# A change to a kernel

A Trainium2 kernel in Tile. Each change is traced through the code before it is run; then its result is given, and at the end why.

## The inputs

From the reference program:

~~~python
kernel_name = 'mk_gnn_resnorm_d1_gnn_r8_62d724'
~~~

The reference program's inputs, by name, type and shape:

~~~text
x: float32 [8192, 256]
src: int32 [131072]
dst: int32 [131072]
edge_attr_64: float32 [131072, 64]
L0_gnn_w_e: float32 [64, 256]
L0_gnn_b_e: float32 [256]
L0_gnn_w1: float32 [256, 256]
L0_gnn_b1: float32 [256]
L0_gnn_w2: float32 [256, 256]
L0_gnn_b2: float32 [256]
L0_gnn_bn1_g: float32 [256]
L0_gnn_bn1_b: float32 [256]
L0_gnn_in_w: float32 [768, 256]
L0_gnn_in_b: float32 [768]
L0_gnn_out_w: float32 [256, 256]
L0_gnn_out_b: float32 [256]
L0_gnn_bn2_g: float32 [256]
L0_gnn_bn2_b: float32 [256]
L0_gnn_m_w1: float32 [256, 512]
L0_gnn_m_b1: float32 [512]
L0_gnn_m_w2: float32 [512, 256]
L0_gnn_m_b2: float32 [256]
L0_gnn_bn3_g: float32 [256]
L0_gnn_bn3_b: float32 [256]
~~~

## The kernel

This version passes the check below.

~~~python
from contextlib import ExitStack
import concourse.bass as bass
import concourse.tile as tile
from concourse import mybir
from concourse.bass import ds
from concourse.masks import make_identity
from concourse._compat import with_exitstack
FP = mybir.dt.float32
I32 = mybir.dt.int32
AF = mybir.ActivationFunctionType
ALU = mybir.AluOpType
AX = mybir.AxisListType
PSUM = bass.MemoryType.PSUM
DRAM = bass.MemoryType.DRAM
PE = mybir.EngineType.PE
P = 128
N, C, E, ED, H, NPG = 8192, 256, 131072, 64, 4, 32
DH = C // H
KC = C // P
BE = 1024
NB = E // BE
NH = 4
WN = P // NH
TJ = BE // NH // P
TB = NH * TJ
NPB = N // NB
WB = 3 * NPB
CH = 512
NCH = N // CH
BPC = NB // NCH
TN = CH // P
GT = P // NPG
NX = 8
ND = 2
AGG_ROWS = N + 2 * P
TE = 8
RS = 1.0 / (1.0 + 1e-5) ** 0.5
LN_EPS = 1e-5
VECS = ["b1", "b2", "bn1_g", "bn1_b", "in_b", "out_b", "bn2_g", "bn2_b", "m_b1", "m_b2", "bn3_g", "bn3_b"]
@with_exitstack
def gnn_kernel(ctx: ExitStack, tc: tile.TileContext, x, src, dst, edge_attr, w, out):
    nc = tc.nc
    const = ctx.enter_context(tc.tile_pool(name="const", bufs=1))
    dram = ctx.enter_context(tc.tile_pool(name="dram", bufs=1, space=DRAM))
    srcd = const.tile([P, ND * NH, TJ], I32, name="srcd")
    nc.sync.dma_start(srcd, src[0 : ND * BE].rearrange("(g p j) -> p g j", p=P, j=TJ))
    ident = const.tile([P, P], FP, name="ident")
    make_identity(nc, ident)
    iota_n = const.tile([P, WB], FP, name="iota_n")
    nc.gpsimd.iota(iota_n, pattern=[[1, WB]], base=0, channel_multiplier=0, allow_small_or_imprecise_dtypes=True)
    iota_p = const.tile([P, 1], FP, name="iota_p")
    nc.gpsimd.iota(iota_p, pattern=[[0, 1]], base=0, channel_multiplier=1, allow_small_or_imprecise_dtypes=True)
    eps_t = const.tile([P, 1], FP, name="eps_t")
    nc.vector.memset(eps_t, LN_EPS)
    xb = dram.tile([N, C], FP, name="xb")
    agg = dram.tile([AGG_ROWS, C], FP, name="agg")
    srci = const.tile([P, NB, TB], I32, name="srci")
    rel = const.tile([P, NB, TB], FP, name="rel")
    wrow = const.tile([P, NB], FP, name="wrow")
    width = const.tile([1, 1], I32, name="width")
    we = const.tile([P, C], FP, name="we")
    be = const.tile([P, C], FP, name="be")
    w1 = const.tile([P, KC, C], FP, name="w1")
    w2 = const.tile([P, KC, C], FP, name="w2")
    mw1 = const.tile([P, KC, 2 * C], FP, name="mw1")
    mw2 = const.tile([P, 2 * KC, C], FP, name="mw2")
    inT = const.tile([P, KC, 3 * C], FP, name="inT")
    outT = const.tile([P, KC, C], FP, name="outT")
    nrows = sum(w[v].shape[0] // P for v in VECS)
    vec = const.tile([P, nrows], FP, name="vec")
    col = {}
    r = 0
    for v in VECS:
        n = w[v].shape[0] // P
        col[v] = (r, n)
        r += n
    def v_(name, i=0, n=1):
        return vec[:, col[name][0] + i : col[name][0] + i + n]
    bd = const.tile([P, TN, H, GT, NPG], FP, name="bd")
    s1 = const.tile([P, KC], FP, name="s1")
    s2 = const.tile([P, KC], FP, name="s2")
    s3 = const.tile([P, KC], FP, name="s3")
    s12 = const.tile([P, KC], FP, name="s12")
    cA = const.tile([P, KC], FP, name="cA")
    c3 = const.tile([P, KC], FP, name="c3")
    fast = ExitStack()
    epool = fast.enter_context(tc.tile_pool(name="edge", bufs=1))
    npool = fast.enter_context(tc.tile_pool(name="node", bufs=1))
    xs_of = {}
    def gather(b):
        xs = epool.tile([P, NH, TJ, C], FP, name="xs", tag="xs", bufs=5)
        for h in range(NH):
            for j in range(TJ):
                idx = srcd[:, b * NH + h, j : j + 1] if b < ND else srci[:, b, h * TJ + j : h * TJ + j + 1]
                nc.gpsimd.indirect_dma_start(
                    out=xs[:, h, j, :],
                    out_offset=None,
                    in_=x if b < NX else xb[:, :],
                    in_offset=bass.IndirectOffsetOnAxis(ap=idx, axis=0),
                )
        xs_of[b] = xs
    ea_of = {}
    def load_edges(b):
        ea = epool.tile([P, NH, TJ * ED], FP, name="ea", tag="ea", bufs=4)
        nc.sync.dma_start(
            ea, edge_attr[b * BE : (b + 1) * BE, :].rearrange("(h p j) d -> p h (j d)", h=NH, j=TJ)
        )
        ea_of[b] = ea
    gather(0)
    load_edges(0)
    gather(1)
    with tc.tile_pool(name="setup", bufs=1) as sp, tc.tile_pool(name="setup_ps", bufs=4, space=PSUM) as sps:
        srci_r = sp.tile([P, BE], I32, name="srci_r", tag="list", bufs=3)
        dsti_r = sp.tile([P, BE], I32, name="dsti_r", tag="list", bufs=3)
        nc.sync.dma_start(srci_r, src.rearrange("(s e) -> s e", s=NB))
        nc.sync.dma_start(dsti_r, dst.rearrange("(s e) -> s e", s=NB))
        nc.scalar.dma_start(be, w["b_e"][None, :].to_broadcast([P, C]))
        for h in range(2):
            nc.scalar.dma_start(we[h * ED : (h + 1) * ED, :], w["w_e"])
        in_r = sp.tile([P, 3 * KC, C], FP, name="in_r")
        out_r = sp.tile([P, KC, C], FP, name="out_r")
        nc.scalar.dma_start(in_r, w["in_w"].rearrange("(o p) c -> p o c", p=P))
        vec_r = sp.tile([nrows, P], FP, name="vec_r")
        for v in VECS:
            r, n = col[v]
            nc.scalar.dma_start(vec_r[r : r + n, :], w[v].rearrange("(r p) -> r p", p=P))
        nc.scalar.dma_start(out_r, w["out_w"].rearrange("(o p) c -> p o c", p=P))
        nc.scalar.dma_start(w1, w["w1"].rearrange("(k p) m -> p k m", p=P))
        nc.scalar.dma_start(w2, w["w2"].rearrange("(k p) m -> p k m", p=P))
        nc.scalar.dma_start(mw1, w["m_w1"].rearrange("(k p) m -> p k m", p=P))
        nc.scalar.dma_start(mw2, w["m_w2"].rearrange("(k p) m -> p k m", p=P))
        load_edges(1)
        srcf = sp.tile([P, NH, P, TJ], FP, name="srcf", tag="list", bufs=3)
        nc.vector.tensor_copy(srcf.rearrange("s h p j -> s (h p j)"), srci_r)
        dstf = sp.tile([P, NH, P, TJ], FP, name="dstf", tag="list", bufs=3)
        nc.vector.tensor_copy(dstf.rearrange("s h p j -> s (h p j)"), dsti_r)
        for h in range(NH):
            ps = sps.tile([P, TJ, NB], FP, name="ps", tag="ps")
            for j in range(TJ):
                nc.tensor.transpose(ps[:, j, :], srcf[:, h, :, j], ident)
            nc.vector.tensor_copy(srci[:, :, h * TJ : (h + 1) * TJ].rearrange("p s j -> p j s"), ps)
        dst3 = dstf.rearrange("s h p j -> s h (p j)")
        lo = sp.tile([P, NH], FP, name="lo")
        hi = sp.tile([P, NH], FP, name="hi")
        nc.vector.tensor_reduce(lo, dst3, AX.X, ALU.min)
        nc.vector.tensor_reduce(hi, dst3, AX.X, ALU.max)
        nc.vector.tensor_sub(dst3, dst3, lo[:, :, None].to_broadcast([P, NH, BE // NH]))
        for h in range(NH):
            ps = sps.tile([P, TJ, NB], FP, name="ps", tag="ps")
            for j in range(TJ):
                nc.tensor.transpose(ps[:, j, :], dstf[:, h, :, j], ident)
            nc.vector.tensor_copy(rel[:, :, h * TJ : (h + 1) * TJ].rearrange("p s j -> p j s"), ps)
        base = sp.tile([P, 1], FP, name="base")
        nc.vector.tensor_scalar(base, iota_p, float(NPB), float(-NPB), ALU.mult, ALU.add)
        over = sp.tile([P, 3, NH], FP, name="over")
        nc.vector.tensor_sub(over[:, 0, :], hi, lo)
        nc.vector.tensor_scalar(over[:, 0, :], over[:, 0, :], float(WN - 1), None, ALU.subtract)
        nc.vector.tensor_scalar(lo, lo, base, None, ALU.subtract)
        nc.vector.tensor_scalar(over[:, 1, :], lo, -1.0, None, ALU.mult)
        nc.vector.tensor_scalar(over[:, 2, :], hi, base, float(WB - 1), ALU.subtract, ALU.subtract)
        worst = sp.tile([P, 1], FP, name="worst")
        nc.vector.tensor_reduce(worst, over.rearrange("p a h -> p (a h)"), AX.X, ALU.max)
        lo2 = sp.tile([P, NH, WN], FP, name="lo2")
        nc.vector.tensor_copy(lo2, lo[:, :, None].to_broadcast([P, NH, WN]))
        iota_w = sp.tile([P, 1], FP, name="iota_w")
        nc.vector.tensor_copy(iota_w, iota_p)
        for h in range(1, NH):
            step = sp.tile([P, 1], FP, name="step", tag="step", bufs=2)
            nc.vector.tensor_scalar(step, iota_p, float(h * WN), float(-WN), ALU.is_ge, ALU.mult)
            nc.vector.tensor_add(iota_w, iota_w, step)
        ps = sps.tile([P, 2, NB], FP, name="ps", tag="ps")
        nc.tensor.transpose(ps[:, 0, :], lo2.rearrange("p h n -> p (h n)"), ident)
        nc.tensor.transpose(ps[:, 1, :], worst.to_broadcast([P, P]), ident)
        nc.vector.tensor_scalar(wrow, ps[:, 0, :], iota_w, None, ALU.add)
        widthf = sp.tile([1, 1], FP, name="widthf")
        nc.vector.tensor_reduce(widthf, ps[0:1, 1, :], AX.X, ALU.max)
        nc.vector.tensor_scalar(widthf, widthf, 0.0, None, ALU.max)
        nc.vector.tensor_copy(width, widthf)
        nc.vector.memset(bd, 0.0)
        for rows, cols, no in ((in_r, inT, 3 * KC), (out_r, outT, KC)):
            for o in range(no):
                ps = sps.tile([P, KC, P], FP, name="ps", tag="ps")
                for k in range(KC):
                    nc.tensor.transpose(ps[:, k, :], rows[:, o, k * P : (k + 1) * P], ident)
                nc.scalar.copy(cols[:, :, o * P : (o + 1) * P], ps)
        ps = sps.tile([P, nrows], FP, name="ps", tag="ps")
        nc.tensor.transpose(ps, vec_r, ident[:nrows, :nrows])
        nc.vector.tensor_copy(vec, ps)
        for s, g in ((s1, "bn1_g"), (s2, "bn2_g"), (s3, "bn3_g")):
            nc.vector.tensor_scalar(s, v_(g, 0, KC), RS, None, ALU.mult)
        nc.vector.tensor_add(s12, s1, s2)
        t1 = sp.tile([P, KC], FP, name="t1")
        t2 = sp.tile([P, KC], FP, name="t2")
        nc.vector.tensor_mul(t1, s1, v_("b2", 0, KC))
        nc.vector.tensor_mul(t2, s2, v_("out_b", 0, KC))
        nc.vector.tensor_add(t1, t1, v_("bn1_b", 0, KC))
        nc.vector.tensor_add(t2, t2, v_("bn2_b", 0, KC))
        nc.vector.tensor_add(cA, t1, t2)
        t3 = sp.tile([P, KC], FP, name="t3")
        nc.vector.tensor_mul(t3, s3, v_("m_b2", 0, KC))
        nc.vector.tensor_add(c3, t3, v_("bn3_b", 0, KC))
        for c in range(NCH):
            tag = ("h1", "y", "zT", "y")[c % 4]
            xp = npool.tile([P, TN, C], FP, name="xp", tag=tag, bufs=2 if tag == "y" else 1)
            rows = slice(c * CH, (c + 1) * CH)
            nc.sync.dma_start(xp, x[rows, :].rearrange("(p t) c -> p t c", p=P))
            nc.vector.tensor_add(xp, xp, be[:, None, :].to_broadcast([P, TN, C]))
            nc.sync.dma_start(xb[rows, :].rearrange("(p t) c -> p t c", p=P), xp)
    def attention(n0, st, pool, bank):
        xn = st["xn"] = pool.tile([P, TN, C], FP, name="xn", tag="xn", bufs=3)
        nc.sync.dma_start(xn, x[ds(n0, CH), :].rearrange("(t p) c -> p t c", p=P))
        xT = st["xT"] = pool.tile([P, KC, CH], FP, name="xT", tag="xT", bufs=3)
        hA = st["hA"] = pool.tile([P, KC, CH], FP, name="hA", tag="hA", bufs=3)
        for k in range(KC):
            ps = bank()
            for t in range(TN):
                nc.tensor.transpose(ps[:, t * P : (t + 1) * P], xn[:, t, k * P : (k + 1) * P], ident)
            nc.scalar.copy(xT[:, k, :], ps)
            nc.scalar.activation(
                hA[:, k, :], xT[:, k, :], AF.Identity, scale=s12[:, k : k + 1], bias=cA[:, k : k + 1]
            )
        yield 0.9
        qk = pool.tile([P, 2 * KC, CH], FP, name="qk", tag="qk")
        for o in range(2 * KC):
            ps = bank()
            for k in range(KC):
                nc.tensor.matmul(
                    ps, inT[:, k, o * P : (o + 1) * P], xT[:, k, :], start=(k == 0), stop=(k == KC - 1)
                )
            nc.scalar.activation(qk[:, o, :], ps, AF.Identity, bias=v_("in_b", o))
            yield 1.7
        vn = pool.tile([P, TN, C], FP, name="vn", tag="vn")
        for t0 in range(0, TN, 2):
            ps = bank()
            for t in range(t0, t0 + 2):
                for k in range(KC):
                    nc.tensor.matmul(
                        ps[:, (t - t0) * C : (t - t0 + 1) * C],
                        xT[:, k, t * P : (t + 1) * P],
                        inT[:, k, 2 * C :],
                        start=(k == 0),
                        stop=(k == KC - 1),
                    )
            nc.vector.tensor_copy(vn[:, t0 : t0 + 2, :].rearrange("p t c -> p (t c)"), ps)
            yield 1.7
        pr = pool.tile([P, TN, H, NPG], FP, name="pr", tag="pr")
        for hh in range(H // 2):
            two = [bank(), bank()]
            for t in range(TN):
                for s in range(2):
                    a = t * P
                    nc.tensor.matmul(
                        two[s][:, a : a + P],
                        qk[s * DH : (s + 1) * DH, hh, a : a + P],
                        qk[s * DH : (s + 1) * DH, KC + hh, a : a + P],
                        start=True,
                        stop=True,
                    )
            for s in range(2):
                ps4 = two[s].rearrange("p (t k) -> p t k", t=TN)
                for g in range(GT):
                    q = slice(g * NPG, (g + 1) * NPG)
                    nc.scalar.copy(pr[q, :, 2 * hh + s, :], ps4[q, :, q])
            yield 0.9
        prf = pr.rearrange("p t h k -> p (t h k)")
        pr3 = pr.rearrange("p t h k -> p (t h) k")
        mx = pool.tile([P, TN * H], FP, name="mx", tag="mx")
        nc.vector.tensor_reduce(mx, pr3, AX.X, ALU.max)
        nc.vector.tensor_sub(pr3, pr3, mx[:, :, None].to_broadcast([P, TN * H, NPG]))
        nc.scalar.activation(prf, prf, AF.Exp, scale=1.0 / DH**0.5)
        sm = pool.tile([P, TN * H], FP, name="sm", tag="sm")
        nc.vector.tensor_reduce(sm, pr3, AX.X, ALU.add)
        nc.vector.reciprocal(sm, sm)
        nc.vector.tensor_mul(pr3, pr3, sm[:, :, None].to_broadcast([P, TN * H, NPG]))
        for g in range(GT):
            q = slice(g * NPG, (g + 1) * NPG)
            nc.vector.transpose(bd[q, :, :, g, :].rearrange("p t h q -> p (t h) q"), pr3[q])
        yield 0.0
        oT = pool.tile([P, KC, CH], FP, name="oT", tag="oT")
        for k in range(KC):
            ps = bank()
            for t in range(TN):
                for s in range(2):
                    h = 2 * k + s
                    nc.tensor.matmul(
                        ps[s * DH : (s + 1) * DH, t * P : (t + 1) * P],
                        vn[:, t, h * DH : (h + 1) * DH],
                        bd[:, t, h].rearrange("p g q -> p (g q)"),
                        start=True,
                        stop=True,
                    )
            nc.scalar.activation(oT[:, k, :], ps, AF.Identity, bias=v_("in_b", 2 * KC + k))
            yield 0.9
        for o in range(KC):
            ps = bank()
            for k in range(KC):
                nc.tensor.matmul(
                    ps, outT[:, k, o * P : (o + 1) * P], oT[:, k, :], start=(k == 0), stop=(k == KC - 1)
                )
            nc.vector.scalar_tensor_tensor(
                hA[:, o, :], ps, s2[:, o : o + 1], hA[:, o, :], op0=ALU.mult, op1=ALU.add
            )
            yield 1.7
    def dense(n0, st, pool, bank):
        xn, tT, hA = st["xn"], st["xT"], st["hA"]
        def layer(wt, nk, o, act):
            ps = bank()
            for k in range(nk):
                nc.tensor.matmul(
                    ps, wt[:, k, o * P : (o + 1) * P], act[:, k, :], start=(k == 0), stop=(k == nk - 1)
                )
            return ps
        h1 = pool.tile([P, KC, CH], FP, name="h1", tag="h1")
        for o in range(KC):
            nc.scalar.activation(h1[:, o, :], layer(w1, KC, o, tT), AF.Relu, bias=v_("b1", o))
            yield 1.7
        for o in range(KC):
            nc.vector.scalar_tensor_tensor(
                hA[:, o, :], layer(w2, KC, o, h1), s1[:, o : o + 1], hA[:, o, :], op0=ALU.mult, op1=ALU.add
            )
            yield 1.7
        m1 = pool.tile([P, 2 * KC, CH], FP, name="m1", tag="m1")
        for o in range(2 * KC):
            nc.scalar.activation(m1[:, o, :], layer(mw1, KC, o, hA), AF.Relu, bias=v_("m_b1", o))
            yield 1.7
        zT = pool.tile([P, KC, CH], FP, name="zT", tag="zT")
        for o in range(KC):
            nc.scalar.activation(
                zT[:, o, :], hA[:, o, :], AF.Identity, scale=s3[:, o : o + 1], bias=c3[:, o : o + 1]
            )
        for o in range(KC):
            nc.vector.scalar_tensor_tensor(
                zT[:, o, :], layer(mw2, 2 * KC, o, m1), s3[:, o : o + 1], zT[:, o, :], op0=ALU.mult, op1=ALU.add
            )
            yield 3.4
        y = pool.tile([P, TN, C], FP, name="y", tag="y", bufs=2)
        st6 = pool.tile([P, TN, 6], FP, name="st", tag="st")
        mv = pool.tile([P, TN, 2], FP, name="mv", tag="mv")
        for t2 in range(0, TN, 2):
            ps = bank()
            for t in range(2):
                for k in range(KC):
                    nc.tensor.transpose(
                        ps[:, t * C + k * P : t * C + (k + 1) * P],
                        zT[:, k, (t2 + t) * P : (t2 + t + 1) * P],
                        ident,
                    )
            nc.vector.tensor_add(y[:, t2 : t2 + 2, :], ps.rearrange("p (t c) -> p t c", t=2), xn[:, t2 : t2 + 2, :])
        for t in range(TN):
            nc.vector.bn_stats(st6[:, t, :], y[:, t, :])
            nc.vector.bn_aggr(mv[:, t, :], st6[:, t, :])
        rstd = pool.tile([P, TN], FP, name="rstd", tag="rstd")
        nc.scalar.activation(rstd, mv[:, :, 1], AF.Sqrt, bias=eps_t)
        nc.vector.reciprocal(rstd, rstd)
        for t in range(TN):
            nc.vector.tensor_scalar(
                y[:, t, :], y[:, t, :], mv[:, t, 0:1], rstd[:, t : t + 1], ALU.subtract, ALU.mult
            )
        nc.sync.dma_start(out[ds(n0, CH), :].rearrange("(t p) c -> p t c", p=P), y)
        yield 0.9
    pps = fast.enter_context(tc.tile_pool(name="fast_ps", bufs=1, space=PSUM))
    chunk = [{} for _ in range(NCH)]
    def bank():
        return pps.tile([P, CH], FP, name="at", tag="at", bufs=2)
    eaT_of, ws_of, l2_of = {}, {}, {}
    def edge_transpose(b):
        ea = ea_of.pop(b)
        tp = pps.tile([P, TB // 2, P], FP, name="tp", tag="sm", bufs=1)
        for u in range(TB // 2):
            h, jj = divmod(u, TJ // 2)
            nc.tensor.transpose(tp[:, u, :], ea[:, h, jj * P : (jj + 1) * P], ident)
        eaT = epool.tile([P, TB // 2, P], FP, name="eaT", tag="eaT", bufs=2)
        nc.scalar.copy(eaT, tp)
        eaT_of[b] = eaT
    def edge_products(b):
        eaT, xs = eaT_of.pop(b), xs_of[b]
        for h in range(0, NH, 2):
            pe = [pps.tile([P, 2, C], FP, name=f"pe{i}", tag=f"pe{i}", bufs=2) for i in range(2)]
            for u in range(2):
                for i in range(2):
                    rows = slice(i * ED, (i + 1) * ED)
                    nc.tensor.matmul(pe[i][:, u, :], eaT[rows, h + u, :], we[rows, :], start=True, stop=True)
            for i in range(2):
                half = xs[:, h : h + 2, i, :]
                nc.vector.tensor_add(half, pe[i], half)
                if b < NX:
                    nc.vector.tensor_add(half, half, be[:, None, :].to_broadcast([P, 2, C]))
            nc.scalar.activation(xs[:, h : h + 2], xs[:, h : h + 2], AF.Relu)
    def edge_sums(b):
        xs = xs_of.pop(b)
        oh = epool.tile([P, TB, WN], FP, name="oh", tag="oh", bufs=2)
        nc.vector.tensor_tensor(
            oh,
            iota_n[:, None, :WN].to_broadcast([P, TB, WN]),
            rel[:, b, :, None].to_broadcast([P, TB, WN]),
            ALU.is_equal,
        )
        pw = pps.tile([P, C], FP, name="pw", tag="sm", bufs=1)
        for j in range(TJ):
            for h in range(NH):
                nc.tensor.matmul(
                    pw[h * WN : (h + 1) * WN, :], oh[:, h * TJ + j, :], xs[:, h, j, :],
                    start=(j == 0), stop=(j == TJ - 1),
                )
        ws = epool.tile([P, C], FP, name="ws", tag="ws", bufs=2)
        nc.scalar.copy(ws, pw)
        ws_of[b] = ws
    def edge_place(b):
        i, odd = divmod(b, 2)
        ws = ws_of.pop(b)
        oh2 = epool.tile([P, WB], FP, name="oh2", tag="oh2", bufs=2)
        nc.vector.tensor_scalar(oh2, iota_n, wrow[:, b : b + 1], None, ALU.is_equal)
        if not odd:
            l2_of[i] = pps.tile([P, KC, 4 * NPB], FP, name="l2", tag="l2", bufs=1)
        l2 = l2_of[i]
        for k in range(KC):
            nc.tensor.matmul(
                l2[:, k, odd * NPB : odd * NPB + WB], ws[:, k * P : (k + 1) * P], oh2,
                start=(not odd and k == 0), stop=bool(odd), skip_group_check=True,
            )
        if odd:
            n = 2 * i * NPB - NPB
            for c in range(max(n, 0) // CH, (min(n + 4 * NPB, N) - 1) // CH + 1):
                a, z = max(n, c * CH), min(n + 4 * NPB, (c + 1) * CH)
                xT = chunk[c]["xT"][:, :, a - c * CH : z - c * CH]
                nc.vector.tensor_add(xT, l2[:, :, a - n : z - n], xT)
    class Work:
        def __init__(self):
            self.gens, self.owed = [], 0.0
        def add(self, *gens):
            self.gens += gens
        def run(self, us):
            self.owed += us
            while self.gens and self.owed > 0:
                g = self.gens.pop(0)
                t = next(g, None)
                if t is not None:
                    self.owed -= t
                    self.gens.append(g)
            if not self.gens:
                self.owed = min(self.owed, 0.0)
    work = Work()
    PER = 39.0 / BPC
    with tc.manual_schedule(engines={PE}):
        for c in range(2):
            for _ in attention(c * CH, chunk[c], npool, bank):
                pass
        edge_transpose(0)
        for b in range(NB + 1):
            if b + 2 < NB:
                load_edges(b + 2)
                gather(b + 2)
            if b % BPC == 3:
                c = b // BPC
                if c + 1 < NCH and c >= 1:
                    work.add(attention((c + 1) * CH, chunk[c + 1], npool, bank))
                if c >= 1:
                    work.add(dense((c - 1) * CH, chunk[c - 1], npool, bank))
            if b + 1 < NB:
                edge_transpose(b + 1)
            if b < NB:
                edge_products(b)
            work.run(PER / 2)
            if b >= 1:
                edge_sums(b - 1)
            work.run(PER / 2)
            if b >= 1:
                edge_place(b - 1)
        work.run(1e9)
        for _ in dense((NCH - 1) * CH, chunk[NCH - 1], npool, bank):
            pass
    fast.close()
    wide = nc.values_load(width[0:1, 0:1])
    with tc.If(wide > 0):
        with tc.tile_pool(name="gen", bufs=1) as pool, tc.tile_pool(name="gen_ps", bufs=1, space=PSUM) as ps_pool:
            iota_g = pool.tile([P, P], FP, name="iota_g")
            nc.vector.tensor_copy(iota_g, iota_n[:, :P])
            before = pool.tile([P, P], FP, name="before")
            nc.vector.tensor_scalar(before, iota_g, iota_p, None, ALU.is_lt)
            spare = pool.tile([P, 1], FP, name="spare")
            nc.vector.tensor_scalar(spare, iota_p, float(AGG_ROWS - P), None, ALU.add)
            zeros = pool.tile([P, C], FP, name="zeros")
            nc.vector.memset(zeros, 0.0)
            nc.sync.dma_start(
                agg.rearrange("(p r) c -> p r c", p=P), zeros[:, None, :].to_broadcast([P, AGG_ROWS // P, C])
            )
            with tc.For_i(0, E, P * TE) as e0:
                ea = pool.tile([P, TE, ED], FP, name="gea")
                nc.sync.dma_start(ea, edge_attr[ds(e0, P * TE), :].rearrange("(p j) d -> p j d", j=TE))
                si = pool.tile([P, TE], I32, name="gsi")
                nc.sync.dma_start(si, src[ds(e0, P * TE)].rearrange("(p j) -> p j", j=TE))
                di = pool.tile([P, TE], I32, name="gdi")
                nc.sync.dma_start(di, dst[ds(e0, P * TE)].rearrange("(p j) -> p j", j=TE))
                df = pool.tile([P, TE], FP, name="gdf")
                nc.vector.tensor_copy(df, di)
                xs = pool.tile([P, TE, C], FP, name="gxs")
                for j in range(TE):
                    nc.gpsimd.indirect_dma_start(
                        out=xs[:, j, :],
                        out_offset=None,
                        in_=xb[:, :],
                        in_offset=bass.IndirectOffsetOnAxis(ap=si[:, j : j + 1], axis=0),
                    )
                for j in range(TE):
                    tp = ps_pool.tile([ED, P], FP, name="gtp", bufs=1)
                    nc.tensor.transpose(tp, ea[:, j, :], ident)
                    et = pool.tile([ED, P], FP, name="get", bufs=2)
                    nc.scalar.copy(et, tp)
                    pe = ps_pool.tile([P, C], FP, name="gpe", bufs=2)
                    nc.tensor.matmul(pe, et, we[:ED, :], start=True, stop=True)
                    msg = pool.tile([P, C], FP, name="gmsg", bufs=2)
                    nc.vector.tensor_add(msg, pe, xs[:, j, :])
                    nc.scalar.activation(msg, msg, AF.Relu)
                    d = df[:, j : j + 1]
                    pt = ps_pool.tile([P, P], FP, name="gpt", bufs=1)
                    nc.tensor.transpose(pt, d.to_broadcast([P, P]), ident)
                    same = pool.tile([P, P], FP, name="gsame", bufs=2)
                    nc.vector.tensor_scalar(same, pt, d, None, ALU.is_equal)
                    pw = ps_pool.tile([P, C], FP, name="gpw", bufs=2)
                    nc.tensor.matmul(pw, same, msg, start=True, stop=True)
                    ws = pool.tile([P, C], FP, name="gws", bufs=2)
                    nc.vector.tensor_copy(ws, pw)
                    dup = pool.tile([P, 4], FP, name="gdup", bufs=2)
                    scr = pool.tile([P, P], FP, name="gscr", bufs=2)
                    nc.vector.scalar_tensor_tensor(
                        scr, same, 1.0, before, op0=ALU.mult, op1=ALU.mult, accum_out=dup[:, 0:1]
                    )
                    nc.vector.tensor_scalar(dup[:, 1:2], dup[:, 0:1], 0.0, None, ALU.is_gt)
                    nc.vector.tensor_sub(dup[:, 2:3], spare, d)
                    nc.vector.tensor_mul(dup[:, 3:4], dup[:, 1:2], dup[:, 2:3])
                    wi = pool.tile([P, 1], I32, name="gwi", bufs=2)
                    nc.vector.tensor_add(wi, dup[:, 3:4], d)
                    nc.gpsimd.indirect_dma_start(
                        out=agg[:, :],
                        out_offset=bass.IndirectOffsetOnAxis(ap=wi[:, :1], axis=0),
                        in_=ws,
                        in_offset=None,
                        compute_op=ALU.add,
                    )
        with tc.tile_pool(name="gfin", bufs=1) as pool, tc.tile_pool(name="gfin_ps", bufs=1, space=PSUM) as ps_pool:
            def gbank():
                return ps_pool.tile([P, CH], FP, name="gat", tag="gat", bufs=4)
            with tc.For_i(0, N, CH) as n0:
                st = {}
                for _ in attention(n0, st, pool, gbank):
                    pass
                tn = pool.tile([P, TN, C], FP, name="tn")
                nc.sync.dma_start(tn, agg[ds(n0, CH), :].rearrange("(t p) c -> p t c", p=P))
                for k in range(KC):
                    ps = gbank()
                    for t in range(TN):
                        nc.tensor.transpose(ps[:, t * P : (t + 1) * P], tn[:, t, k * P : (k + 1) * P], ident)
                    nc.vector.tensor_add(st["xT"][:, k, :], ps, st["xT"][:, k, :])
                for _ in dense(n0, st, pool, gbank):
                    pass
_WEIGHTS = ["w_e", "b_e", "w1", "b1", "w2", "b2", "bn1_g", "bn1_b", "in_w", "in_b", "out_w", "out_b",
            "bn2_g", "bn2_b", "m_w1", "m_b1", "m_w2", "m_b2", "bn3_g", "bn3_b"]
_INS = ["x", "src", "dst", "edge_attr_64"] + [f"L0_gnn_{n}" for n in _WEIGHTS]
def kernel(**inputs):
    import numpy as _np
    import concourse.bacc as _bacc
    from concourse.bass_utils import run_bass_kernel_spmd as _run
    nc = _bacc.Bacc("TRN2", target_bir_lowering=False, num_devices=1)
    arrays, args = {}, {}
    for name in _INS:
        a = _np.ascontiguousarray(inputs[name])
        arrays[f"in_{name}_dram"] = a
        args[name] = nc.dram_tensor(
            f"in_{name}_dram", a.shape, mybir.dt.from_np(a.dtype), kind="ExternalInput"
        ).ap()
    out = nc.dram_tensor("out_0_dram", (N, C), FP, kind="ExternalOutput").ap()
    with tile.TileContext(nc) as tc:
        gnn_kernel(
            tc, args["x"], args["src"], args["dst"], args["edge_attr_64"],
            {n: args[f"L0_gnn_{n}"] for n in _WEIGHTS}, out,
        )
    r = _run(nc, [arrays], core_ids=[0])
    return r.results[0]["out_0_dram"]
~~~

## The check

Each version is built for the chip and then run in the instruction-level simulator with its race detector on. The run must end, and the outputs must be finite and agree with the reference within bounds. A version can fail by a data race, a semaphore race, a deadlock, NaN or inf, wrong values, a read of memory that it has not written, or a refusal by the build. The simulator fills memory that was never written with NaN and refuses most reads of bytes that still belong to an earlier tile. Tile gives a tile its slot at its first write; tiles of one tag take their slots in the order in which the code first writes them, while other ready work may be reordered; a deadlock over slots is found when the kernel is built. The race detector takes semaphore waits and drains, with what follows from them, as order. Queue order serves between TensorE's matmuls and transposes, except in the row-tile case below; on another engine it does not order a compute instruction's write after an earlier compute instruction's read, whatever the distance. It also counts as data races, when nothing orders them, two engines on one PSUM bank and 32-partition quadrant, reads included; two matmuls from different row tiles of one tiling mode into one bank and quadrant; and two Pool instructions in which different Q7 cores both read or both write the same 16 partitions, the cores being counted from each operand's start partition. A wait on an engine's compute instruction covers its earlier compute instructions. Most reads of SBUF or PSUM bytes last written under another tensor's name are refused, padding included.

## Change 1, to the kernel above

~~~diff
--- before.py
+++ after.py
@@ -24,13 +24,14 @@
 TJ = BE // NH // P
 TB = NH * TJ
 NPB = N // NB
-WB = 3 * NPB
+WB = 160
+WL = 48
 CH = 512
 NCH = N // CH
 BPC = NB // NCH
 TN = CH // P
 GT = P // NPG
-NX = 8
+NX = 13
 ND = 2
 AGG_ROWS = N + 2 * P
 TE = 8
@@ -88,7 +89,7 @@
     npool = fast.enter_context(tc.tile_pool(name="node", bufs=1))
     xs_of = {}
     def gather(b):
-        xs = epool.tile([P, NH, TJ, C], FP, name="xs", tag="xs", bufs=5)
+        xs = epool.tile([P, NH, TJ, C], FP, name="xs", tag="xs", bufs=6)
         for h in range(NH):
             for j in range(TJ):
                 idx = srcd[:, b * NH + h, j : j + 1] if b < ND else srci[:, b, h * TJ + j : h * TJ + j + 1]
@@ -110,15 +111,15 @@
     load_edges(0)
     gather(1)
     with tc.tile_pool(name="setup", bufs=1) as sp, tc.tile_pool(name="setup_ps", bufs=4, space=PSUM) as sps:
-        srci_r = sp.tile([P, BE], I32, name="srci_r", tag="list", bufs=3)
-        dsti_r = sp.tile([P, BE], I32, name="dsti_r", tag="list", bufs=3)
+        srci_r = npool.tile([P, BE], I32, name="srci_r", tag="y", bufs=2)
+        dsti_r = npool.tile([P, BE], I32, name="dsti_r", tag="y", bufs=2)
         nc.sync.dma_start(srci_r, src.rearrange("(s e) -> s e", s=NB))
         nc.sync.dma_start(dsti_r, dst.rearrange("(s e) -> s e", s=NB))
         nc.scalar.dma_start(be, w["b_e"][None, :].to_broadcast([P, C]))
         for h in range(2):
             nc.scalar.dma_start(we[h * ED : (h + 1) * ED, :], w["w_e"])
-        in_r = sp.tile([P, 3 * KC, C], FP, name="in_r")
-        out_r = sp.tile([P, KC, C], FP, name="out_r")
+        in_r = npool.tile([P, 3 * KC, C], FP, name="in_r", tag="m1")
+        out_r = npool.tile([P, KC, C], FP, name="out_r", tag="h1")
         nc.scalar.dma_start(in_r, w["in_w"].rearrange("(o p) c -> p o c", p=P))
         vec_r = sp.tile([nrows, P], FP, name="vec_r")
         for v in VECS:
@@ -130,9 +131,9 @@
         nc.scalar.dma_start(mw1, w["m_w1"].rearrange("(k p) m -> p k m", p=P))
         nc.scalar.dma_start(mw2, w["m_w2"].rearrange("(k p) m -> p k m", p=P))
         load_edges(1)
-        srcf = sp.tile([P, NH, P, TJ], FP, name="srcf", tag="list", bufs=3)
+        srcf = npool.tile([P, NH, P, TJ], FP, name="srcf", tag="zT")
         nc.vector.tensor_copy(srcf.rearrange("s h p j -> s (h p j)"), srci_r)
-        dstf = sp.tile([P, NH, P, TJ], FP, name="dstf", tag="list", bufs=3)
+        dstf = npool.tile([P, NH, P, TJ], FP, name="dstf", tag="y", bufs=2)
         nc.vector.tensor_copy(dstf.rearrange("s h p j -> s (h p j)"), dsti_r)
         for h in range(NH):
             ps = sps.tile([P, TJ, NB], FP, name="ps", tag="ps")
@@ -151,7 +152,7 @@
                 nc.tensor.transpose(ps[:, j, :], dstf[:, h, :, j], ident)
             nc.vector.tensor_copy(rel[:, :, h * TJ : (h + 1) * TJ].rearrange("p s j -> p j s"), ps)
         base = sp.tile([P, 1], FP, name="base")
-        nc.vector.tensor_scalar(base, iota_p, float(NPB), float(-NPB), ALU.mult, ALU.add)
+        nc.vector.tensor_scalar(base, iota_p, float(NPB), float(-WL), ALU.mult, ALU.add)
         over = sp.tile([P, 3, NH], FP, name="over")
         nc.vector.tensor_sub(over[:, 0, :], hi, lo)
         nc.vector.tensor_scalar(over[:, 0, :], over[:, 0, :], float(WN - 1), None, ALU.subtract)
@@ -199,18 +200,11 @@
         t3 = sp.tile([P, KC], FP, name="t3")
         nc.vector.tensor_mul(t3, s3, v_("m_b2", 0, KC))
         nc.vector.tensor_add(c3, t3, v_("bn3_b", 0, KC))
-        for c in range(NCH):
-            tag = ("h1", "y", "zT", "y")[c % 4]
-            xp = npool.tile([P, TN, C], FP, name="xp", tag=tag, bufs=2 if tag == "y" else 1)
-            rows = slice(c * CH, (c + 1) * CH)
-            nc.sync.dma_start(xp, x[rows, :].rearrange("(p t) c -> p t c", p=P))
-            nc.vector.tensor_add(xp, xp, be[:, None, :].to_broadcast([P, TN, C]))
-            nc.sync.dma_start(xb[rows, :].rearrange("(p t) c -> p t c", p=P), xp)
     def attention(n0, st, pool, bank):
-        xn = st["xn"] = pool.tile([P, TN, C], FP, name="xn", tag="xn", bufs=3)
+        xn = st["xn"] = pool.tile([P, TN, C], FP, name="xn", tag="xn", bufs=4)
         nc.sync.dma_start(xn, x[ds(n0, CH), :].rearrange("(t p) c -> p t c", p=P))
-        xT = st["xT"] = pool.tile([P, KC, CH], FP, name="xT", tag="xT", bufs=3)
-        hA = st["hA"] = pool.tile([P, KC, CH], FP, name="hA", tag="hA", bufs=3)
+        xT = st["xT"] = pool.tile([P, KC, CH], FP, name="xT", tag="xT", bufs=4)
+        hA = st["hA"] = pool.tile([P, KC, CH], FP, name="hA", tag="hA", bufs=4)
         for k in range(KC):
             ps = bank()
             for t in range(TN):
@@ -301,29 +295,31 @@
                 hA[:, o, :], ps, s2[:, o : o + 1], hA[:, o, :], op0=ALU.mult, op1=ALU.add
             )
             yield 1.7
-    def dense(n0, st, pool, bank):
-        xn, tT, hA = st["xn"], st["xT"], st["hA"]
+    def dense(n0, st, pool, bank, t_a=0, t_z=TN):
+        nt = t_z - t_a
+        cs, ts, part = slice(t_a * P, t_z * P), slice(t_a, t_z), nt / TN
+        xn, tT, hA = st["xn"][:, ts, :], st["xT"][:, :, cs], st["hA"][:, :, cs]
         def layer(wt, nk, o, act):
-            ps = bank()
+            ps = bank()[:, : nt * P]
             for k in range(nk):
                 nc.tensor.matmul(
                     ps, wt[:, k, o * P : (o + 1) * P], act[:, k, :], start=(k == 0), stop=(k == nk - 1)
                 )
             return ps
-        h1 = pool.tile([P, KC, CH], FP, name="h1", tag="h1")
+        h1 = pool.tile([P, KC, CH], FP, name="h1", tag="h1")[:, :, : nt * P]
         for o in range(KC):
             nc.scalar.activation(h1[:, o, :], layer(w1, KC, o, tT), AF.Relu, bias=v_("b1", o))
-            yield 1.7
+            yield 1.7 * part
         for o in range(KC):
             nc.vector.scalar_tensor_tensor(
                 hA[:, o, :], layer(w2, KC, o, h1), s1[:, o : o + 1], hA[:, o, :], op0=ALU.mult, op1=ALU.add
             )
-            yield 1.7
-        m1 = pool.tile([P, 2 * KC, CH], FP, name="m1", tag="m1")
+            yield 1.7 * part
+        m1 = pool.tile([P, 2 * KC, CH], FP, name="m1", tag="m1")[:, :, : nt * P]
         for o in range(2 * KC):
             nc.scalar.activation(m1[:, o, :], layer(mw1, KC, o, hA), AF.Relu, bias=v_("m_b1", o))
-            yield 1.7
-        zT = pool.tile([P, KC, CH], FP, name="zT", tag="zT")
+            yield 1.7 * part
+        zT = pool.tile([P, KC, CH], FP, name="zT", tag="zT")[:, :, : nt * P]
         for o in range(KC):
             nc.scalar.activation(
                 zT[:, o, :], hA[:, o, :], AF.Identity, scale=s3[:, o : o + 1], bias=c3[:, o : o + 1]
@@ -332,32 +328,31 @@
             nc.vector.scalar_tensor_tensor(
                 zT[:, o, :], layer(mw2, 2 * KC, o, m1), s3[:, o : o + 1], zT[:, o, :], op0=ALU.mult, op1=ALU.add
             )
-            yield 3.4
-        y = pool.tile([P, TN, C], FP, name="y", tag="y", bufs=2)
+            yield 3.4 * part
+        y = pool.tile([P, TN, C], FP, name="y", tag="y", bufs=2)[:, :nt, :]
         st6 = pool.tile([P, TN, 6], FP, name="st", tag="st")
         mv = pool.tile([P, TN, 2], FP, name="mv", tag="mv")
-        for t2 in range(0, TN, 2):
-            ps = bank()
-            for t in range(2):
+        for t2 in range(0, nt, 2):
+            n2 = min(2, nt - t2)
+            ps = bank()[:, : n2 * C].rearrange("p (t c) -> p t c", t=n2)
+            for t in range(n2):
                 for k in range(KC):
                     nc.tensor.transpose(
-                        ps[:, t * C + k * P : t * C + (k + 1) * P],
-                        zT[:, k, (t2 + t) * P : (t2 + t + 1) * P],
-                        ident,
-                    )
-            nc.vector.tensor_add(y[:, t2 : t2 + 2, :], ps.rearrange("p (t c) -> p t c", t=2), xn[:, t2 : t2 + 2, :])
-        for t in range(TN):
+                        ps[:, t, k * P : (k + 1) * P], zT[:, k, (t2 + t) * P : (t2 + t + 1) * P], ident
+                    )
+            nc.vector.tensor_add(y[:, t2 : t2 + n2, :], ps, xn[:, t2 : t2 + n2, :])
+        for t in range(nt):
             nc.vector.bn_stats(st6[:, t, :], y[:, t, :])
             nc.vector.bn_aggr(mv[:, t, :], st6[:, t, :])
         rstd = pool.tile([P, TN], FP, name="rstd", tag="rstd")
-        nc.scalar.activation(rstd, mv[:, :, 1], AF.Sqrt, bias=eps_t)
-        nc.vector.reciprocal(rstd, rstd)
-        for t in range(TN):
+        nc.scalar.activation(rstd[:, :nt], mv[:, :nt, 1], AF.Sqrt, bias=eps_t)
+        nc.vector.reciprocal(rstd[:, :nt], rstd[:, :nt])
+        for t in range(nt):
             nc.vector.tensor_scalar(
                 y[:, t, :], y[:, t, :], mv[:, t, 0:1], rstd[:, t : t + 1], ALU.subtract, ALU.mult
             )
-        nc.sync.dma_start(out[ds(n0, CH), :].rearrange("(t p) c -> p t c", p=P), y)
-        yield 0.9
+        nc.sync.dma_start(out[ds(n0 + t_a * P, nt * P), :].rearrange("(t p) c -> p t c", p=P), y)
+        yield 0.9 * part
     pps = fast.enter_context(tc.tile_pool(name="fast_ps", bufs=1, space=PSUM))
     chunk = [{} for _ in range(NCH)]
     def bank():
@@ -406,56 +401,74 @@
         nc.scalar.copy(ws, pw)
         ws_of[b] = ws
     def edge_place(b):
-        i, odd = divmod(b, 2)
+        alone = b >= NB - 2
+        odd = 0 if alone else b % 2
         ws = ws_of.pop(b)
         oh2 = epool.tile([P, WB], FP, name="oh2", tag="oh2", bufs=2)
         nc.vector.tensor_scalar(oh2, iota_n, wrow[:, b : b + 1], None, ALU.is_equal)
         if not odd:
-            l2_of[i] = pps.tile([P, KC, 4 * NPB], FP, name="l2", tag="l2", bufs=1)
-        l2 = l2_of[i]
+            l2_of[0] = pps.tile([P, KC, NPB + WB], FP, name="l2", tag="l2", bufs=1)
+        l2 = l2_of[0]
         for k in range(KC):
             nc.tensor.matmul(
                 l2[:, k, odd * NPB : odd * NPB + WB], ws[:, k * P : (k + 1) * P], oh2,
-                start=(not odd and k == 0), stop=bool(odd), skip_group_check=True,
-            )
-        if odd:
-            n = 2 * i * NPB - NPB
-            for c in range(max(n, 0) // CH, (min(n + 4 * NPB, N) - 1) // CH + 1):
-                a, z = max(n, c * CH), min(n + 4 * NPB, (c + 1) * CH)
+                start=(not odd and k == 0), stop=bool(odd or alone), skip_group_check=True,
+            )
+        if odd or alone:
+            n = (b - odd) * NPB - WL
+            end = n + odd * NPB + WB
+            for c in range(max(n, 0) // CH, (min(end, N) - 1) // CH + 1):
+                a, z = max(n, c * CH), min(end, (c + 1) * CH)
                 xT = chunk[c]["xT"][:, :, a - c * CH : z - c * CH]
                 nc.vector.tensor_add(xT, l2[:, :, a - n : z - n], xT)
+    xp_of = {}
+    def copy_x(i):
+        for c in range(2 * i - 2, 2 * i):
+            if c >= 0:
+                nc.sync.dma_start(xb[c * CH : (c + 1) * CH, :].rearrange("(p t) c -> p t c", p=P), xp_of.pop(c))
+        for c in range(2 * i, min(2 * i + 2, NCH)):
+            tag = ("h1", "y", "zT", "y")[c % 4]
+            xp = xp_of[c] = npool.tile([P, TN, C], FP, name="xp", tag=tag, bufs=2 if tag == "y" else 1)
+            nc.sync.dma_start(xp, x[c * CH : (c + 1) * CH, :].rearrange("(p t) c -> p t c", p=P))
+            nc.vector.tensor_add(xp, xp, be[:, None, :].to_broadcast([P, TN, C]))
     class Work:
         def __init__(self):
-            self.gens, self.owed = [], 0.0
-        def add(self, *gens):
-            self.gens += gens
+            self.streams, self.turn, self.owed = ([], []), 0, 0.0
+        def add(self, stream, gen):
+            self.streams[stream].append(gen)
         def run(self, us):
             self.owed += us
-            while self.gens and self.owed > 0:
-                g = self.gens.pop(0)
-                t = next(g, None)
-                if t is not None:
-                    self.owed -= t
-                    self.gens.append(g)
-            if not self.gens:
-                self.owed = min(self.owed, 0.0)
+            while self.owed > 0 and any(self.streams):
+                gens = self.streams[self.turn]
+                self.turn = 1 - self.turn
+                while gens:
+                    t = next(gens[0], None)
+                    if t is not None:
+                        self.owed -= t
+                        break
+                    gens.pop(0)
+            self.owed = min(self.owed, 0.0)
     work = Work()
     PER = 39.0 / BPC
     with tc.manual_schedule(engines={PE}):
-        for c in range(2):
-            for _ in attention(c * CH, chunk[c], npool, bank):
-                pass
+        first = [attention(c * CH, chunk[c], npool, bank) for c in range(2)]
+        for g in first:
+            next(g)
+        for g in first:
+            work.add(0, g)
         edge_transpose(0)
         for b in range(NB + 1):
             if b + 2 < NB:
                 load_edges(b + 2)
+            if b <= NCH // 2:
+                copy_x(b)
+            if b + 2 < NB:
                 gather(b + 2)
-            if b % BPC == 3:
-                c = b // BPC
-                if c + 1 < NCH and c >= 1:
-                    work.add(attention((c + 1) * CH, chunk[c + 1], npool, bank))
-                if c >= 1:
-                    work.add(dense((c - 1) * CH, chunk[c - 1], npool, bank))
+            c, at = divmod(b, BPC)
+            if at == 0 and 1 <= c < NCH - 1:
+                work.add(0, attention((c + 1) * CH, chunk[c + 1], npool, bank))
+            if at == 3 and 1 <= c < NCH:
+                work.add(1, dense((c - 1) * CH, chunk[c - 1], npool, bank))
             if b + 1 < NB:
                 edge_transpose(b + 1)
             if b < NB:
@@ -463,12 +476,16 @@
             work.run(PER / 2)
             if b >= 1:
                 edge_sums(b - 1)
-            work.run(PER / 2)
+            if b < NB:
+                work.run(PER / 2)
             if b >= 1:
                 edge_place(b - 1)
+            if b == NB - 2:
+                work.add(1, dense((NCH - 1) * CH, chunk[NCH - 1], npool, bank, 0, 2))
+            if b == NB - 1:
+                work.add(1, dense((NCH - 1) * CH, chunk[NCH - 1], npool, bank, 2, 3))
+        work.add(1, dense((NCH - 1) * CH, chunk[NCH - 1], npool, bank, 3, 4))
         work.run(1e9)
-        for _ in dense((NCH - 1) * CH, chunk[NCH - 1], npool, bank):
-            pass
     fast.close()
     wide = nc.values_load(width[0:1, 0:1])
     with tc.If(wide > 0):
~~~

### Trace

1. Hunks in order.
- Constants: `WB` goes 192 to 160, `WL = 48`, `NX` 8 to 13.
- `xs` gets 6 slots.
- Setup lists move from `sp` to `npool` tags `y`, `m1`, `h1`, `zT`.
- `base` uses `-WL`.
- The `xb` copy loop leaves setup and becomes `copy_x`.
- `xn`, `xT`, `hA` get 4 slots.
- `dense` takes a tile range.
- `edge_place` uses a 224-column `l2` and single blocks at the end.
- `Work` has two streams, and the main loop issues differently.

2. Space. In bytes per partition, const is about 41,056 (`bd` 8192, `inT` 6144, `srci` and `rel` 4096 each). Edge pool: `xs` 49,152, `ea` 8192, `eaT` 4096, `oh` 2048, `ws` 2048, `oh2` 1280, making 66,816. Node pool: three tags of 16,384, `qk` 8192, `m1` 8192, `y` 8192, `vn`, `oT`, `h1`, `zT` 4096 each, `pr` 2048, small ones about 300, making about 92,450. Sum about 200,320, plus under 2 KiB for what is left in `sp`. The Trainium skill's SBUF page gives about 208 KiB (212,992) usable, so about 11 KB remains. PSUM tags still make 2+1+2+2+1 = 8 banks.

3. Setup tags. Does a list wait on itself? `y` has two slots: `srci_r`, `dsti_r`, then `dstf`. `dstf` is first written after `tensor_copy(srcf..., srci_r)`, the last read of `srci_r`, so its slot comes free. `srcf` sits alone in `zT`, `in_r` (6144 of 8192) in `m1`, `out_r` in `h1`. Their last readers are setup transposes, all coded before the PE section. Nothing circular.

4. `copy_x`. At b=0, xp 0 (`h1`) and 1 (`y`) are loaded. At b=1 those are stored, and 2 (`zT`) and 3 (`y`) loaded. At b=8, 14 and 15 are stored and `range(16, 16)` loads none. Each slot's earlier holder is stored before the next holder of that tag is written. The first `dense` is added at b=11, after every xp. Load and store use the same `(p t)` layout. All 16 chunks are thus coded by b=8.

5. Does a gather read `xb` too early? `in_=x if b < NX else xb[:, :]`: block 13 is gathered at b=11, after the last store in the code. `xb` is a DRAM tile, so the whole-tensor read gets its dependency on every store. Blocks 0 to 12 read `x`, and `if b < NX` adds `be` to exactly those. The sides agree. The sixth `xs` slot only relaxes reuse: xs(b+2) replaces xs(b-4), last read by `edge_sums(b-4)` at iteration b-3.

6. Window. `base` is 64s-48, and over[2] tests hi-base against 159, so a narrow input has destinations in 64s-48 to 64s+111. `iota_n` has 160 columns; the general path takes `[:, :P]`, 128. Rows whose target lies past 159 match no column and carry zero sums. A wide input still goes to `tc.If(wide > 0)`.

7. `l2` is 2×224×4 = 1792 bytes, one bank. Even block, k=0: `start` clears the bank's bits and writes columns 0 to 159; k=1 has clear bits at its own columns and overwrites. Odd block: columns 64 to 159 add, 160 to 223 overwrite. So all 224 are written before the read. For b=126 and 127, `odd` is 0: 160 columns are written and end = n+160. For b=0, n=-48, a=0, and the slice starts at 48. For b=127, n=8080 and z is cut to 8192, slice 0 to 112. No unwritten column is read. TensorE order serves the adds.

8. Can a placement change `xT` before attention has read it for q, k and v? The first is pair (0,1), placed at iteration 2. Budget is 4.875 per iteration, given in halves of 2.4375. b=0: two qk steps, owed -0.9625, then a third, -0.225. b=1: the fourth qk and first vn, -1.1875, then the second vn, -0.45. Every read of `xT` in attention(0) is thus coded before the placement. The `hA` start is in the first `next(g)`.

9. Chunk 1 is first touched by pair (6,7), n=336, end=560, at iteration 8. By then 39 has been granted, against 17.2 for the rest of attention(0) and 10.2 for chunk 1 through vn. It holds.

10. Middle trips. Attention costs 18.1 and dense 21.3, 39.4 per 39 granted, so lag grows about 0.4 a chunk, some 5 at the end. `attention(c+1)` is added at b=8c; pair (8c+6, 8c+7) first touches that chunk at iteration 8c+8. Through vn it needs 11.1, plus the dense steps alternating with it, which is about four iterations of the eight. The `chunk[c]["xT"]` key exists by then too.

11. Dense too early? Pair (8c, 8c+1) starts at 512c-48 and is the last to reach chunk c-1, placed at 8c+2. `dense(c-1)` is added at 8c+3. For chunk 15: after block 125 only nodes from 8016 can change, and part 0:2 ends at 7936. After 126 only from 8080, and part 2:3 ends at 8064. Part 3:4 follows block 127. attention(15), added at b=112, is exhausted long before these parts. `work.run(1e9)` drains both streams.

12. Slot deadlock under PE's fixed order? `attention(c+1)` takes the slots of chunk c-3. That chunk's dense was added at 8(c-2)+3 and, with the lag, is fully issued soon after 8(c-1), before b=8c. Each stream runs one generator at a time, so single-slot `qk`, `h1`, `m1` are taken in sequence. The two primed attentions write only `xn`, `xT`, `hA` and banks before their first yield. No bank is held across a yield, and `two` uses exactly both slots.

13. `dense` with nt=1: `bank()[:, :256]` rearranged to one group, transposes write 128 columns each, bn_stats on one tile, `rstd[:, :1]`, and a store of 128 rows at n0+256 (part 2:3) or n0+384 (part 3:4). Only written parts are read. nt=2 and nt=4 match the old form. In the general path `n0 + t_a * P` adds 0 to a loop value; the acceptance of that sum is the builder's and is not printed. `gfin` with four slots stays near 94 KiB above const.

14. Weighing. No certain fault appears. The riskiest new access is `nc.vector.tensor_add(xT, l2[:, :, a - n : z - n], xT)` against attention's reads of `xT`; `work.run(PER / 2)`, twice before each `edge_place`, has those reads coded in time. A smaller risk remains in slot scheduling. The forecast is a pass.

Verdict before the run: it passes the check (chance of passing: 88 in 100).

### Result

The version passed the check. It also gave the right result on a Trainium2 chip.

## Why change 1 passed

A near version deadlocked:

~~~text
DeadlockException: Deadlock detected!
Tile h1_12627 (needed by I-12631, InstActivation from kernel.py::312) is waiting for a slot of tag 'h1' (without tag= or offset=, a tile's tag is its name) of pool 'node' (bufs=1); all of that tag's slots are held by h1_12591.
Tile zT_12720 (needed by I-12721, InstActivation from kernel.py::325) is waiting for a slot of tag 'zT' (without tag= or offset=, a tile's tag is its name) of pool 'node' (bufs=1); all of that tag's slots are held by zT_12648.
[cut]
~~~

From that version to this one (the hunks that bear on the fault; 2 others are left out):

~~~diff
--- before.py
+++ after.py
@@ -435,17 +434,19 @@
     class Work:
         def __init__(self):
-            self.gens, self.owed = [], 0.0
-        def add(self, *gens):
-            self.gens += gens
+            self.streams, self.turn, self.owed = ([], []), 0, 0.0
+        def add(self, stream, gen):
+            self.streams[stream].append(gen)
         def run(self, us):
             self.owed += us
-            while self.gens and self.owed > 0:
-                g = self.gens.pop(0)
-                t = next(g, None)
-                if t is not None:
-                    self.owed -= t
-                    self.gens.append(g)
-            if not self.gens:
-                self.owed = min(self.owed, 0.0)
+            while self.owed > 0 and any(self.streams):
+                gens = self.streams[self.turn]
+                self.turn = 1 - self.turn
+                while gens:
+                    t = next(gens[0], None)
+                    if t is not None:
+                        self.owed -= t
+                        break
+                    gens.pop(0)
+            self.owed = min(self.owed, 0.0)
     work = Work()
     PER = 39.0 / BPC
@@ -465,7 +467,7 @@
             c, at = divmod(b, BPC)
             if at == 0 and 1 <= c < NCH - 1:
-                work.add(attention((c + 1) * CH, chunk[c + 1], npool, bank))
+                work.add(0, attention((c + 1) * CH, chunk[c + 1], npool, bank))
             if at == 3 and 1 <= c < NCH:
-                work.add(dense((c - 1) * CH, chunk[c - 1], npool, bank))
+                work.add(1, dense((c - 1) * CH, chunk[c - 1], npool, bank))
             if b + 1 < NB:
                 edge_transpose(b + 1)
@@ -480,8 +482,8 @@
                 edge_place(b - 1)
             if b == NB - 2:
-                work.add(dense((NCH - 1) * CH, chunk[NCH - 1], npool, bank, 0, 2))
+                work.add(1, dense((NCH - 1) * CH, chunk[NCH - 1], npool, bank, 0, 2))
             if b == NB - 1:
-                work.add(dense((NCH - 1) * CH, chunk[NCH - 1], npool, bank, 2, 3))
-        work.add(dense((NCH - 1) * CH, chunk[NCH - 1], npool, bank, 3, 4))
+                work.add(1, dense((NCH - 1) * CH, chunk[NCH - 1], npool, bank, 2, 3))
+        work.add(1, dense((NCH - 1) * CH, chunk[NCH - 1], npool, bank, 3, 4))
         work.run(1e9)
     fast.close()
~~~

The easiest break is in the slots of `dense`. `h1`, `m1` and `zT` have one slot each in pool `node`, and `with tc.manual_schedule(engines={PE})` keeps TensorE in code order. Two `dense` generators issued alternately would wait on each other. The second one's first `w1` matmuls precede the first one's `w2` matmuls in the code, and their Relu needs the `h1` slot that those `w2` matmuls must free. With only two `at` banks, TensorE then cannot advance.

The near version shows this. It put every generator in one list and rotated it with `self.gens.append(g)`. Its message has one `h1` tile waiting while "all of that tag's slots are held by h1_12591", and the same for `zT`. The message does not name the generators. They are likely the parts of chunk 15, added at b = 126, 127 and after the loop.

Here `work.add(1, ...)` puts every `dense` of the fast path in one stream. `t = next(gens[0], None)` resumes only its head, and `gens.pop(0)` follows only exhaustion, so one `dense` ends before the next begins. The rule is the message's, read with the code.

The kernel before the change also rotated a list. There the last `dense` ran in a plain loop after `work.run(1e9)`, and the others were added eight blocks apart.

The trace in hindsight. The forecast was right. Step 12 decided it: "Each stream runs one generator at a time", with single-slot tags taken in sequence. One detail is false: step 14 says `work.run(PER / 2)` comes twice before each `edge_place`, but at b = 128 `if b < NB` skips the second run before `edge_place(127)`. This is harmless, since attention(15) is exhausted long before. Step 14 ranked the `xT` placement above slot scheduling, while the near version's failure was over slots; step 12 had already closed that risk. Step 13 left open whether the builder accepts `n0 + t_a * P`; the build settles it. Step 5 relied on Tile's dependency tracking for the `xb` stores and gathers, and the race detector raised nothing there. The wide path under `tc.If(wide > 0)` is built, but whether these inputs execute it is not shown.

To carry over. When generators that share single-slot tags are interleaved under a fixed TensorE order, check that two users of one tag cannot be live at once, above all at the tail where several pieces are queued close together.
